# A change to a kernel

A Trainium2 kernel in Tile. Each change is traced through the code before it is run; then its result is given, and at the end why.

## The inputs

From the reference program:

~~~python
kernel_name = 'mk_decoder_postln_d1_seqx_r4_461b4e'
~~~

The reference program's inputs, by name, type and shape:

~~~text
x: float32 [8, 256, 256]
ctx_1024: float32 [8, 256, 256]
L0_attn_diff: float32 [4, 256, 256]
L0_attn_h_in_proj_w: float32 [1024, 256]
L0_attn_h_conv_w: float32 [512, 4]
L0_attn_h_conv_b: float32 [512]
L0_attn_h_x_proj_w: float32 [48, 512]
L0_attn_h_dt_proj_w: float32 [512, 16]
L0_attn_h_dt_proj_b: float32 [512]
L0_attn_h_A_log: float32 [512, 16]
L0_attn_h_D_param: float32 [512]
L0_attn_h_out_proj_w: float32 [256, 512]
L0_attn_d_in_proj_w: float32 [1024, 256]
L0_attn_d_conv_w: float32 [512, 4]
L0_attn_d_conv_b: float32 [512]
L0_attn_d_x_proj_w: float32 [48, 512]
L0_attn_d_dt_proj_w: float32 [512, 16]
L0_attn_d_dt_proj_b: float32 [512]
L0_attn_d_A_log: float32 [512, 16]
L0_attn_d_D_param: float32 [512]
L0_attn_d_out_proj_w: float32 [256, 512]
L0_xattn_Wq: float32 [256, 256]
L0_xattn_bq: float32 [256]
L0_xattn_Wk: float32 [256, 256]
L0_xattn_bk: float32 [256]
L0_xattn_Wv: float32 [256, 256]
L0_xattn_bv: float32 [256]
L0_xattn_Wo: float32 [256, 256]
L0_xattn_bo: float32 [256]
L0_xattn_W1: float32 [256, 1024]
L0_xattn_b1: float32 [1024]
L0_xattn_W2: float32 [1024, 256]
L0_xattn_b2: float32 [256]
L0_xattn_ln1_g: float32 [256]
L0_xattn_ln1_b: float32 [256]
L0_xattn_ln2_g: float32 [256]
L0_xattn_ln2_b: float32 [256]
L0_ffn_router_w: float32 [160, 256]
L0_ffn_expert_bias: float32 [160]
L0_ffn_w_gate: float32 [160, 128, 256]
L0_ffn_w_down: float32 [160, 256, 128]
L0_ffn_w_gate_shared: float32 [128, 256]
L0_ffn_w_down_shared: float32 [256, 128]
~~~

## The kernel

This version passes the check below. Parts that the changes do not touch are left out, as marked.

~~~python
from contextlib import ExitStack
import concourse.bass as bass
import concourse.tile as tile
from concourse import mybir
from concourse.bass_types import dram_disjoint_views
from concourse.masks import make_identity
from concourse._compat import with_exitstack
F32 = mybir.dt.float32
AF = mybir.ActivationFunctionType
ALU = mybir.AluOpType
AX = mybir.AxisListType
P = 128
B, S, D = 8, 256, 256
KD = D // P
TT = S // P
DI = 512
KI = DI // P
NS = 16
RK = 16
NTAP = 4
FF = 1024
KF = FF // P
NE = 160
TOPK = 8
ROUTED_SCALE = 2.5
EPS = 1e-5
NG = 4
LEAD = 3
# ... lines 29 to 39 stand in the diff
C_DTB = C_CONVB + KI
C_D = C_DTB + KI
C_ALOG = C_D + KI
C_BQ = C_ALOG + KI * NS
# ... lines 44 to 52 left out
def decoder_layer(
# ... lines 54 to 70 left out
    shared: bass.AP,
    out: bass.AP,
):
    nc = tc.nc
# ... lines 75 to 80 stand in the diff
    make_identity(nc, ident)
    eps = keep.tile([P, 1], F32, name="eps")
# ... lines 83 to 105 stand in the diff
    nc.vector.memset(ones, 1.0)
    before_me = keep.tile([P, P], F32, name="before_me")
    nc.gpsimd.affine_select(
        out=before_me, in_=ones, pattern=[[1, P]], compare_op=ALU.is_gt, fill=0.0, base=0, channel_multiplier=-1
# ... lines 110 to 117 stand in the diff
        rs = small.tile([P, TT], F32, tag="rs", name=f"rs_{name}")
        nm = small.tile([P, TT], F32, tag="nm", name=f"nm_{name}")
        nb = small.tile([P, TT], F32, tag="nb", name=f"nb_{name}")
        for c in range(TT):
# ... lines 122 to 127 stand in the diff
        for c in range(TT):
            nc.scalar.activation(nb[:, c : c + 1], nm[:, c : c + 1], AF.Identity, scale=rs[:, c : c + 1])
        return rs, nb
    def layernorm(dst, src, name):
        rs, nb = scaling(src, name)
        for c in range(TT):
            nc.scalar.activation(
                dst[:, c, :], src[:, c, :], AF.Identity, bias=nb[:, c : c + 1], scale=rs[:, c : c + 1]
            )
    def turned(src, name):
        pt = bank(f"pt_{name}").rearrange("p (k t) -> p k t", k=KD)
        for k in range(KD):
            for c in range(TT):
                nc.tensor.transpose(pt[:, k, c * P : (c + 1) * P], src[:, c, k * P : (k + 1) * P], ident)
        return pt
    def mid(row, n):
# ... lines 144 to 159 stand in the diff
            return t
        def load_x(b):
            xt = m2.tile([P, KD, S], F32, tag="xt", name=f"xt_{b}")
# ... lines 163 to 177 left out
        rt_sb = weight(router, KD, NE, "rt_sb")
        none = wts.tile([P, D], F32, name="none")
        nc.gpsimd.memset(none, BIG)
# ... lines 181 to 193 stand in the diff
        diag = wts.tile([P, KI, P], F32, name="diag")
        for k in range(KI):
            nc.vector.tensor_scalar_mul(diag[:, k, :], ident, cv[:, C_D + k : C_D + k + 1])
# ... lines 197 to 201 left out
        def head(b, xt, made):
            u = m1.tile([P, KI, S], F32, tag="u", name=f"u_{b}")
            sz = m2.tile([P, KI, S], F32, tag="sz", name=f"sz_{b}")
# ... lines 205 to 213 left out
            for j in range(KI // 2):
                pj = projected(j)
                yield
                for e in range(2):
                    k = 2 * j + e
                    nc.scalar.activation(
                        u[:, k, :], pj[:, e, :], AF.Identity, bias=cv[:, C_CONVB + k : C_CONVB + k + 1],
                        scale=cv[:, C_CONVW + (k + 1) * NTAP - 1 : C_CONVW + (k + 1) * NTAP],
# ... lines 222 to 231 left out
                    if e == 0:
                        yield
            for j in range(KI // 2):
# ... lines 235 to 243 stand in the diff
            yield
            xd = m2.tile([RK + 2 * NS, S], F32, tag="xd", name=f"xd_{b}")
            nc.scalar.copy(xd, px[: RK + 2 * NS, :S])
# ... lines 247 to 263 left out
            nc.scalar.activation(e, v, AF.Abs)
            yield
            nc.scalar.activation(e, e, AF.Exp, scale=-1.0)
# ... lines 267 to 275 stand in the diff
            nc.vector.scalar_tensor_tensor(delta, v, 0.0, delta, ALU.max, ALU.add)
            du = m2.tile([P, KI, S], F32, tag="du", name=f"du_{b}")
            nc.gpsimd.tensor_mul(du, delta, u)
# ... lines 279 to 289 left out
        def decays(b, n, made):
            for k in range(KI):
                nc.scalar.activation(
                    decay[k // 2][:, k % 2, 1:], made["delta"][:, k, 1:], AF.Exp,
                    scale=na[:, k * NS + n : k * NS + n + 1],
                )
        def scans(b, n, made):
            gf = made.pop(n)
            for j in range(KI // 2):
                part = slice(j * NT, (j + 1) * NT)
# ... lines 300 to 302 left out
        def output(b, n, made):
# ... lines 304 to 308 left out
            if n == 0:
                made["ya"] = [acc.tile([P, NT], F32, tag="acc", name=f"ya_{b}_{j}") for j in range(KI // 2)]
# ... lines 311 to 319 left out
        def rest(b, sz, ya):
# ... lines 321 to 367 left out
            pt = turned(x1, f"x1_{b}")
# ... lines 369 to 371 left out
            pq = projected(wq, x1t, "qt")
# ... lines 373 to 384 left out
            yield
            yield
            scale = 1.0 / 16.0
# ... lines 388 to 393 stand in the diff
                nc.scalar.activation(
                    prob[:, c, :], psc[:, c, :], AF.Exp, bias=top[:, c : c + 1], scale=scale,
                    accum_out=total[:, c : c + 1],
# ... lines 397 to 399 left out
            pt = turned(prob, f"prob_{b}")
# ... lines 401 to 411 left out
            at = a1.tile([P, KD, S], F32, tag="x1t", name=f"at_{b}")
# ... lines 413 to 431 left out
            for k in range(KD):
                nc.scalar.activation(
                    x2t[:, k, :], pt[:, k, :], AF.Identity, bias=cv[:, C_H1 + k : C_H1 + k + 1],
                    scale=cv[:, C_G1 + k : C_G1 + k + 1],
# ... lines 436 to 438 left out
            ht = a1.tile([P, KF, S], F32, tag="ht", name=f"ht_{b}")
            for j in range(KF // 2):
                ph = bank(f"ph_{b}_{j}").rearrange("p (e t) -> p e t", e=2)
# ... lines 442 to 464 left out
            nc.gpsimd.tensor_add(x2, x2, x1)
            yield
            yield
# ... lines 468 to 473 stand in the diff
            yield
            xt = x3_t[:, :, b * S : (b + 1) * S]
            nc.scalar.copy(xt, pt)
            pl = bank(f"pl_{b}")[:, : TT * NE].rearrange("p (c e) -> p c e", c=TT)
            for c in range(TT):
                for k in range(KD):
                    nc.tensor.matmul(
                        pl[:, c, :], xt[:, k, c * P : (c + 1) * P], rt_sb[:, k, :], start=(k == 0), stop=(k == KD - 1)
                    )
# ... lines 483 to 490 stand in the diff
            best = small.tile([P, TT, TOPK], F32, tag="best", name=f"best_{b}")
            which = small.tile([P, TT, TOPK], mybir.dt.uint32, tag="which", name=f"which_{b}")
            whichf = small.tile([P, TT, TOPK], F32, tag="whichf", name=f"whichf_{b}")
            den = small.tile([P, TT], F32, tag="den", name=f"den_{b}")
# ... lines 495 to 504 left out
            pn = bank(f"pn_{b}")
            for c in range(TT):
                at = pn[:, c * NE : (c + 1) * NE]
                nc.tensor.matmul(at, before_me, chosen[:, c, :], start=True, stop=False)
                nc.tensor.matmul(at, ones, so_far, start=False, stop=True)
                nc.gpsimd.tensor_add(so_far, so_far, chosen[:, c, :])
# ... lines 511 to 519 stand in the diff
                nc.vector.scalar_tensor_tensor(key, at, 1.0, chosen[:, c, :], ALU.add, ALU.mult)
                nc.vector.max(place[:, c, :], key)
# ... lines 522 to 531 stand in the diff
                nc.vector.tensor_tensor(
                    match, ordered[:, c, :, None].to_broadcast([P, TOPK, TOPK]),
# ... lines 534 to 550 stand in the diff
        def go(stages):
            while stages:
                try:
                    return next(stages[0])
                except StopIteration:
                    stages.pop(0)
# ... lines 557 to 568 stand in the diff
                    if b + 1 < B:
                        heads.append(head(b + 1, load_x(b + 1), rows_made[b + 1]))
                    if b == 0:
# ... lines 572 to 584 left out
                if n == 0 and b > 0:
                    before = rows_made[b - 1]
# ... lines 587 to 592 left out
                output(b, n, made)
                go(rests)
                go(heads)
# ... lines 596 to 816 stand in the diff
        return np.asarray(inputs[name])
    def columns(v, width=1):
        return v.reshape(-1, P, width).transpose(1, 0, 2).reshape(P, -1)
# ... lines 820 to 859 left out
def kernel(**inputs):
# ... lines 861 to 864 left out
    for name, a in laid_out(inputs).items():
        arrays[f"in_{name}_dram"] = a
        args.append(
            nc.dram_tensor(f"in_{name}_dram", a.shape, mybir.dt.from_np(a.dtype), kind="ExternalInput").ap()
        )
    args.append(nc.dram_tensor("out_0_dram", (B, S, D), F32, kind="ExternalOutput").ap())
# ... lines 871 to 874 left out
~~~

## The check

Each version is built for the chip and then run in the instruction-level simulator with its race detector on. The run must end, and the outputs must be finite and agree with the reference within bounds. A version can fail by a data race, a semaphore race, a deadlock, NaN or inf, wrong values, a read of memory that it has not written, or a refusal by the build. The simulator fills memory that was never written with NaN and refuses most reads of bytes that still belong to an earlier tile. Tile gives a tile its slot at its first write; tiles of one tag take their slots in the order in which the code first writes them, while other ready work may be reordered; a deadlock over slots is found when the kernel is built.

## Change 1, to the kernel above

~~~diff
--- before.py
+++ after.py
@@ -29,11 +29,14 @@
 NT = 512
 T = B * S
 NTT = T // P
-NBLK = T * TOPK // P + NE
-QB = -(-NBLK // P)
-LANES = 8
-USUAL = T * TOPK // P + NE // 2 + LANES
 PER = T // P
+AFTER = B - 2
+FIRST = 68
+FEW = 32
+GROUP = P // FEW
+MOST = T * TOPK // P + NE
+USUAL = 64
+USUAL_FEW = 20
 BIG = float(1 << 20)
 C_CONVW = 0
 C_CONVB = C_CONVW + KI * NTAP
@@ -75,6 +78,7 @@
     PSUM = bass.MemoryType.PSUM
     keep = ctx.enter_context(tc.tile_pool(name="keep", bufs=1))
     pools = {}
+    blk = ctx.enter_context(tc.tile_pool(name="blk", bufs=1))
     small = ctx.enter_context(tc.tile_pool(name="small", bufs=4))
     dram = ctx.enter_context(tc.tile_pool(name="dram", bufs=1, space=bass.MemoryType.DRAM))
     ident = keep.tile([P, P], F32, name="ident")
@@ -83,23 +87,20 @@
     nc.vector.memset(eps, EPS)
     x3_t = keep.tile([P, KD, B * S], F32, name="x3_t")
     x3_d = dram.tile([T, D], F32, name="x3_d")
-    y_d = dram.tile([NBLK * P, D], F32, name="y_d")
-    tab_d = dram.tile([NE * T, 1], F32, name="tab_d")
+    x3a_d = dram.tile([AFTER * S, D], F32, name="x3a_d")
+    y_d = dram.tile([T * TOPK, D], F32, name="y_d")
+    tab_d = dram.tile([NE * T, 2], F32, name="tab_d")
     tab_views = dram_disjoint_views(tab_d, NTT * TOPK)
-    wts_all = keep.tile([P, NTT, TOPK], F32, name="wts_all")
-    which_all = keep.tile([P, NTT, TOPK], F32, name="which_all")
-    place_all = keep.tile([P, NTT, TOPK], F32, name="place_all")
-    first_place = keep.tile([P, NE], F32, name="first_place")
-    nc.gpsimd.iota(first_place, pattern=[[T, NE]], base=0, channel_multiplier=0, allow_small_or_imprecise_dtypes=True)
+    y_views = dram_disjoint_views(y_d, FIRST + MOST + NE // GROUP)
+    pair_all = keep.tile([P, NTT, TOPK, 2], F32, name="pair_all")
     so_far = keep.tile([P, NE], F32, name="so_far")
     nc.gpsimd.iota(so_far, pattern=[[T // P, NE]], base=0, channel_multiplier=0, allow_small_or_imprecise_dtypes=True)
     tiny = keep.tile([P, 1], F32, name="tiny")
     nc.vector.memset(tiny, 1e-9)
     expert_no = keep.tile([P, NE], F32, name="expert_no")
     nc.gpsimd.iota(expert_no, pattern=[[1, NE]], base=0, channel_multiplier=0, allow_small_or_imprecise_dtypes=True)
-    pair_no = keep.tile([P, NTT, TOPK], F32, name="pair_no")
     nc.gpsimd.iota(
-        pair_no, pattern=[[P * TOPK, NTT], [1, TOPK]], base=0, channel_multiplier=TOPK,
+        pair_all[:, :, :, 0], pattern=[[P * TOPK, NTT], [1, TOPK]], base=0, channel_multiplier=TOPK,
         allow_small_or_imprecise_dtypes=True,
     )
     ones = keep.tile([P, P], F32, name="ones")
@@ -110,8 +111,12 @@
     )
     def bank(name):
         return pools["ps"].tile([P, NT], F32, tag="ps", name=name)
-    def exps():
-        return nc.scalar.preload_act_table_set("natural_log_exp_and_others")
+    loaded = [""]
+    def tables(name):
+        if loaded[0] != name:
+            nc.scalar.preload_act_table_set(name)
+        loaded[0] = name
+    EXPS = "natural_log_exp_and_others"
     def scaling(src, name):
         st = small.tile([P, TT, 6], F32, tag="st", name=f"st_{name}")
         mv = small.tile([P, TT, 2], F32, tag="mv", name=f"mv_{name}")
@@ -122,6 +127,7 @@
             nc.vector.bn_stats(st[:, c, :], src[:, c, :])
         for c in range(TT):
             nc.vector.bn_aggr(mv[:, c, :], st[:, c, :])
+        tables(EXPS)
         nc.scalar.activation(rs, mv[:, :, 1], AF.Ln, bias=eps)
         nc.scalar.activation(rs, rs, AF.Exp, scale=-0.5)
         nc.scalar.activation(nm, mv[:, :, 0], AF.Identity, scale=-1.0)
@@ -144,16 +150,17 @@
         return row[:, None, :].to_broadcast([P, n, row.shape[-1]])
     with ExitStack() as first:
         wts = first.enter_context(tc.tile_pool(name="wts", bufs=1))
-        m1 = first.enter_context(tc.tile_pool(name="m1", bufs=1))
-        m2 = first.enter_context(tc.tile_pool(name="m2", bufs=2))
-        m3 = first.enter_context(tc.tile_pool(name="m3", bufs=3))
-        m4 = first.enter_context(tc.tile_pool(name="m4", bufs=4))
         pools["ps"] = first.enter_context(tc.tile_pool(name="ps_front", bufs=2, space=PSUM))
-        acc = first.enter_context(tc.tile_pool(name="acc_front", bufs=2, space=PSUM))
-        held = first.enter_context(tc.tile_pool(name="held", bufs=1, space=PSUM))
         a1 = first.enter_context(tc.tile_pool(name="a1", bufs=1))
         a2 = first.enter_context(tc.tile_pool(name="a2", bufs=2))
         dr = first.enter_context(tc.tile_pool(name="dr", bufs=2, space=bass.MemoryType.DRAM))
+        scan = first.enter_context(ExitStack())
+        m1 = scan.enter_context(tc.tile_pool(name="m1", bufs=1, side="right"))
+        m2 = scan.enter_context(tc.tile_pool(name="m2", bufs=2, side="right"))
+        m3 = scan.enter_context(tc.tile_pool(name="m3", bufs=3, side="right"))
+        m4 = scan.enter_context(tc.tile_pool(name="m4", bufs=4, side="right"))
+        acc = scan.enter_context(tc.tile_pool(name="acc_front", bufs=2, space=PSUM, side="right"))
+        held = scan.enter_context(tc.tile_pool(name="held", bufs=1, space=PSUM, side="right"))
         def weight(src, k, n, name):
             t = wts.tile([P, k, n], F32, name=name)
             nc.sync.dma_start(t, src.rearrange("(k p) n -> p k n", p=P))
@@ -181,13 +188,10 @@
         def fill():
             w = none.shape[-1]
             v = tab_d.rearrange("(i p n) o -> p i (n o)", p=P, n=w // 2)
-            nc.sync.dma_start(v, none[:, None, : w // 2].to_broadcast([P, NE * T * 2 // (P * w), w // 2]))
-            nc.sync.dma_start(
-                y_d[USUAL * P :, :].rearrange("(p a n) d -> p a (n d)", p=P, n=w // D),
-                none[:, None, :].to_broadcast([P, (NBLK - USUAL) * D // w, w]),
-            )
+            nc.sync.dma_start(v, none[:, None, :].to_broadcast([P, NE * T * 2 // (P * w), w]))
+            nc.sync.dma_start(y_d[0:1, :], none[0:1, :])
         na = wts.tile([P, KI * NS], F32, name="na")
-        exps()
+        tables(EXPS)
         nc.scalar.activation(na, cv[:, C_ALOG : C_ALOG + KI * NS], AF.Exp)
         nc.vector.tensor_scalar_mul(na, na, -1.0)
         hb = rv[:, R_H1 : R_H1 + D]
@@ -235,9 +239,10 @@
                 pz = projected(KI // 2 + j)
                 yield
                 nc.scalar.copy(sz[:, 2 * j : 2 * j + 2, :], pz)
+            tables("silu_and_others")
             nc.scalar.activation(u, u, AF.Silu)
             nc.scalar.activation(sz, sz, AF.Silu)
-            exps()
+            tables(EXPS)
             px = bank(f"px_{b}")
             for k in range(KI):
                 nc.tensor.matmul(px[: RK + 2 * NS, :S], xp_sb[:, k, :], u[:, k, :], start=(k == 0), stop=(k == KI - 1))
@@ -267,9 +272,9 @@
             nc.scalar.activation(delta, e, AF.Identity, bias=ones[:, 0:1])
             yield
             nc.vector.scalar_tensor_tensor(e, delta, 1.0, e, ALU.subtract, ALU.subtract)
-            nc.scalar.preload_act_table_set("natural_log")
+            tables("natural_log")
             nc.scalar.activation(delta, delta, AF.Ln)
-            exps()
+            tables(EXPS)
             nc.gpsimd.tensor_sub(delta, delta, e)
             yield
             yield
@@ -388,6 +393,7 @@
             top = small.tile([P, TT], F32, tag="top", name=f"top_{b}")
             nc.vector.tensor_reduce(top, psc, AX.X, ALU.max)
             nc.scalar.activation(top, top, AF.Identity, scale=-scale)
+            tables(EXPS)
             total = small.tile([P, TT], F32, tag="total", name=f"total_{b}")
             prob = a1.tile([P, TT, S], F32, tag="prob", name=f"prob_{b}")
             for c in range(TT):
@@ -468,6 +474,8 @@
             x3 = a1.tile([P, TT, D], F32, tag="x2t", name=f"x3_{b}")
             layernorm(x3, x2, f"x3_{b}")
             nc.sync.dma_start(x3_d[b * S : (b + 1) * S, :].rearrange("(c p) d -> p c d", p=P), x3)
+            if b < AFTER:
+                nc.sync.dma_start(x3a_d[b * S : (b + 1) * S, :].rearrange("(c p) d -> p c d", p=P), x3)
             yield
             yield
             pt = turned(x3, f"x3_{b}")
@@ -483,8 +491,9 @@
             yield
             pr = a1.tile([P, TT, NE], F32, tag="pr", name=f"pr_{b}")
             nc.vector.tensor_add(pr, pl, mid(rv[:, R_EB : R_EB + NE], TT))
+            tables("sigmoid_and_others")
             nc.scalar.activation(pr, pr, AF.Sigmoid)
-            exps()
+            tables(EXPS)
             yield
             yield
             chosen = a1.tile([P, TT, NE], F32, tag="chosen", name=f"chosen_{b}")
@@ -511,9 +520,10 @@
             nc.vector.reciprocal(den, den)
             yield
             yield
-            place = place_all[:, b * TT : (b + 1) * TT, :]
+            place = small.tile([P, TT, TOPK], F32, tag="place", name=f"place_{b}")
             placei = small.tile([P, TT, TOPK], mybir.dt.int32, tag="placei", name=f"placei_{b}")
             expert = small.tile([P, TT, TOPK], mybir.dt.int32, tag="expert", name=f"expert_{b}")
+            ordered = small.tile([P, TT, TOPK], F32, tag="ordered", name=f"ordered_{b}")
             for c in range(TT):
                 at = pn[:, c * NE : (c + 1) * NE]
                 key = a1.tile([P, NE], F32, tag="key", name=f"key_{b}_{c}")
@@ -522,10 +532,7 @@
             nc.vector.tensor_scalar_add(place, place, -1.0)
             nc.vector.tensor_copy(placei, place)
             nc.vector.tensor_single_scalar(expert, placei, T.bit_length() - 1, op=ALU.logical_shift_right)
-            ordered = which_all[:, b * TT : (b + 1) * TT, :]
             nc.vector.tensor_copy(ordered, expert)
-            scattered.append(scatter(b, placei))
-            yield
             for c in range(TT):
                 i = b * TT + c
                 match = a1.tile([P, TOPK, TOPK], F32, tag="match", name=f"match_{b}_{c}")
@@ -534,17 +541,20 @@
                     whichf[:, c, None, :].to_broadcast([P, TOPK, TOPK]), ALU.is_equal,
                 )
                 nc.vector.tensor_mul(match, match, best[:, c, None, :].to_broadcast([P, TOPK, TOPK]))
-                nc.vector.tensor_reduce(wts_all[:, i, :], match, AX.X, ALU.add)
+                w = small.tile([P, TOPK], F32, tag="w", name=f"w_{b}_{c}")
+                nc.vector.tensor_reduce(w, match, AX.X, ALU.add)
                 nc.vector.tensor_scalar(
-                    wts_all[:, i, :], wts_all[:, i, :], den[:, c : c + 1], ROUTED_SCALE, ALU.mult, ALU.mult
+                    pair_all[:, i, :, 1], w, den[:, c : c + 1], ROUTED_SCALE, ALU.mult, ALU.mult
                 )
+            scattered.append(scatter(b, placei))
+            yield
         def scatter(b, placei):
             for c in range(TT):
                 for j in range(TOPK):
                     i = b * TT + c
                     nc.gpsimd.indirect_dma_start(
                         out=tab_views[i * TOPK + j], out_offset=bass.IndirectOffsetOnAxis(ap=placei[:, c, j : j + 1], axis=0),
-                        in_=pair_no[:, i, j : j + 1], in_offset=None,
+                        in_=pair_all[:, i, j, :], in_offset=None,
                     )
                     if j % 2:
                         yield
@@ -557,12 +567,139 @@
         rows_made = [{} for _ in range(B)]
         heads, rests, scattered = [], [], []
         E_ = mybir.EngineType
+        I32 = mybir.dt.int32
+        block_no = blk.tile([P, -(-MOST // P)], F32, name="block_no")
+        nc.gpsimd.iota(
+            block_no, pattern=[[P, block_no.shape[-1]]], base=0, channel_multiplier=1, allow_small_or_imprecise_dtypes=True
+        )
+        lists = {}
+        def counted(name, some):
+            total = bank(f"total_{name}")[:, :NE]
+            nc.tensor.matmul(total, ones, so_far, start=True, stop=True)
+            cnt = some([P, NE], "cnt", f"cnt_{name}")
+            nc.vector.scalar_tensor_tensor(cnt, expert_no, float(-T), total, ALU.mult, ALU.add)
+            return cnt
+        def upto(t, nblk):
+            nc.vector.tensor_tensor_scan(t, ones[:, 0:1].to_broadcast([P, NE]), nblk, 0.0, ALU.mult, ALU.add)
+            return t
+        def listed(name, q, ends, nblk, start, n, some, kept):
+            of = kept.tile([P, 1], F32, name=f"of_{name}_{q}")
+            pre = kept.tile([P, 1], F32, name=f"pre_{name}_{q}")
+            row = kept.tile([P, 1], F32, name=f"row_{name}_{q}")
+            rowi = kept.tile([P, 1], I32, name=f"rowi_{name}_{q}")
+            bn = block_no[:, q : q + 1]
+            junk = some([P, NE], "junk", f"ejunk_{name}_{q}")
+            nc.vector.tensor_scalar(junk, ends, bn, None, ALU.is_le, ALU.add, accum_out=of)
+            de = some([P, P], "de", f"de_{name}_{q}")
+            nc.vector.tensor_scalar_mul(de, ident, of)
+            pe = bank(f"pe_{name}_{q}")
+            nc.tensor.matmul(pe[:, :P], ones, de, start=True, stop=True)
+            experts_at = kept.tile([P, P], I32, name=f"experts_{name}_{q}")
+            nc.vector.tensor_copy(experts_at, pe[:, :P])
+            junk = some([P, NE], "junk", f"bjunk_{name}_{q}")
+            nc.vector.scalar_tensor_tensor(junk, ends, bn, nblk, ALU.is_le, ALU.mult, accum_out=pre)
+            nc.vector.tensor_sub(row, bn, pre)
+            if start is not None:
+                junk = some([P, NE], "junk", f"sjunk_{name}_{q}")
+                nc.vector.scalar_tensor_tensor(junk, expert_no, of, start, ALU.is_equal, ALU.mult, accum_out=pre)
+                nc.vector.tensor_add(row, row, pre)
+            nc.vector.scalar_tensor_tensor(row, of, float(T // n), row, ALU.mult, ALU.add)
+            nc.vector.tensor_copy(rowi, row)
+            yield
+            got = some([P, 2 * n], "got", f"got_{name}_{q}")
+            nc.vector.memset(got, BIG)
+            nc.gpsimd.indirect_dma_start(
+                out=got, out_offset=None, in_=tab_d.rearrange("(r n) o -> r (n o)", n=n),
+                in_offset=bass.IndirectOffsetOnAxis(ap=rowi, axis=0),
+                bounds_check=NE * T // n - 1, oob_is_err=False,
+            )
+            yield
+            yield
+            yield
+            pq = bank(f"pq_{name}_{q}")[:, : 2 * P].rearrange("p (o r) -> p o r", o=2)
+            for o in range(2):
+                nc.tensor.transpose(pq[:n, o, :], got[:, o::2], ident)
+            yield
+            per = P // n
+            pairs = kept.tile([P, P // per], I32, name=f"pairs_{name}_{q}")
+            wt = kept.tile([P, P // per], F32, name=f"wt_{name}_{q}")
+            tokens = kept.tile([P, P // per], I32, name=f"tokens_{name}_{q}")
+            for g in range(per):
+                nc.vector.tensor_copy(pairs[g * n : (g + 1) * n, :], pq[:n, 0, g::per])
+                nc.vector.tensor_copy(wt[g * n : (g + 1) * n, :], pq[:n, 1, g::per])
+            nc.vector.tensor_single_scalar(tokens, pairs, TOPK.bit_length() - 1, op=ALU.logical_shift_right)
+            lists[name, q] = experts_at, pairs, wt, tokens
+        def first_list():
+            room = m1.tile([P, KI * S], F32, tag="v", name="room")
+            at = {}
+            def some(shape, tag, name):
+                if tag not in at:
+                    at[tag] = sum(w for _, w in at.values()), shape[1]
+                return room[:, at[tag][0] : at[tag][0] + shape[1]]
+            whole, ends = some([P, NE], "whole", ""), some([P, NE], "ends", "")
+            wholei = blk.tile([P, NE], I32, name="wholei")
+            nc.vector.tensor_copy(wholei, counted("a", some))
+            nc.vector.tensor_single_scalar(wholei, wholei, P.bit_length() - 1, op=ALU.logical_shift_right)
+            nc.vector.tensor_copy(whole, wholei)
+            upto(ends, whole)
+            done = blk.tile([P, NE], F32, name="done")
+            nc.vector.tensor_sub(done, whole, ends)
+            nc.vector.tensor_scalar_add(done, done, float(FIRST))
+            nc.vector.scalar_tensor_tensor(done, done, 0.0, whole, ALU.max, ALU.min)
+            lists["done"] = done
+            yield
+            yield from listed("a", 0, ends, whole, None, P, some, blk)
+        def other_lists(kept, temps):
+            def some(shape, tag, name):
+                return temps.tile(shape, F32, tag=tag, name=name)
+            done = lists["done"]
+            cnt = counted("b", some)
+            nc.vector.scalar_tensor_tensor(cnt, done, float(-P), cnt, ALU.mult, ALU.add)
+            cnti, lefti = (kept.tile([P, NE], I32, name=n) for n in ("cnti", "lefti"))
+            whole, left, nblk, ends, few, few_ends, start = (
+                kept.tile([P, NE], F32, name=n)
+                for n in ("whole_b", "left", "nblk", "ends_b", "few", "few_ends", "start_c")
+            )
+            nc.vector.tensor_copy(cnti, cnt)
+            nc.vector.tensor_single_scalar(lefti, cnti, P - 1, op=ALU.bitwise_and)
+            nc.vector.tensor_single_scalar(cnti, cnti, P.bit_length() - 1, op=ALU.logical_shift_right)
+            nc.vector.tensor_copy(whole, cnti)
+            nc.vector.tensor_copy(left, lefti)
+            nc.vector.scalar_tensor_tensor(nblk, left, float(FEW), whole, ALU.is_gt, ALU.add)
+            upto(ends, nblk)
+            yield
+            lists["b"] = ends, nblk, done, P, some, kept
+            more = listed("b", 0, *lists["b"])
+            next(more)
+            nc.vector.tensor_single_scalar(few, left, 0.0, op=ALU.is_gt)
+            nc.vector.scalar_tensor_tensor(few, left, float(FEW), few, ALU.is_le, ALU.mult)
+            upto(few_ends, few)
+            nc.vector.tensor_add(start, done, whole)
+            nc.vector.tensor_scalar_mul(start, start, float(GROUP))
+            rest_of, few_rest = (kept.tile([P, 1], F32, name=n) for n in ("rest_of", "few_rest"))
+            nc.vector.tensor_scalar_add(rest_of, ends[:, NE - 1 : NE], float(-USUAL))
+            nc.vector.tensor_scalar_add(few_rest, few_ends[:, NE - 1 : NE], float(-USUAL_FEW * GROUP))
+            nc.vector.tensor_tensor(rest_of, rest_of, few_rest, ALU.max)
+            nc.vector.tensor_scalar(rest_of, rest_of, 0.0, 1.0, ALU.max, ALU.add)
+            resti = kept.tile([P, 1], I32, name="resti")
+            nc.vector.tensor_copy(resti, rest_of)
+            lists["more"] = resti
+            lists["c"] = few_ends, few, start, FEW, some, kept
+            few_more = listed("c", 0, *lists["c"])
+            next(few_more)
+            yield
+            while True:
+                a, c = next(more, 0), next(few_more, 0)
+                if a == 0 and c == 0:
+                    return
+                yield
         with tc.manual_schedule(engines={E_.PE, E_.Activation, E_.DVE, E_.Pool}):
             for _ in head(0, xt0, rows_made[0]):
                 pass
             nc.gpsimd.tensor_add(hb, hb, rv[:, R_B2 : R_B2 + D])
             steps = [(b, n) for b in range(B) for n in range(NS)]
             ahead = 0
+            listing = None
             for i, (b, n) in enumerate(steps):
                 made = rows_made[b]
                 if n == 0:
@@ -596,221 +733,208 @@
                 go(scattered)
                 if len(rests) > 1:
                     go(rests)
-            rests.append(rest(B - 1, made["sz"], made["ya"]))
-            while rests:
+                if b == AFTER + 1 and len(rests) == 1 and not scattered:
+                    listing = [first_list()] if listing is None else listing
+                    go(listing)
+            while listing:
+                go(listing)
+            while len(rests):
                 go(rests)
-            while scattered:
-                go(scattered)
-    I32 = mybir.dt.int32
-    blk = ctx.enter_context(tc.tile_pool(name="blk", bufs=1))
-    pools["ps"] = ctx.enter_context(tc.tile_pool(name="ps", bufs=4, space=PSUM))
-    acc = ctx.enter_context(tc.tile_pool(name="acc", bufs=4, space=PSUM))
-    b2 = ctx.enter_context(tc.tile_pool(name="b2", bufs=2))
-    b3 = ctx.enter_context(tc.tile_pool(name="b3", bufs=3))
-    b4 = ctx.enter_context(tc.tile_pool(name="b4", bufs=4))
-    sh = blk.tile([P, KD * P + D], F32, name="sh")
-    nc.sync.dma_start(sh, shared)
-    nblk = blk.tile([P, NE], F32, name="nblk")
-    nblki = blk.tile([P, NE], I32, name="nblki")
-    upto = blk.tile([P, NE], F32, name="upto")
-    total = bank("total")[:, :NE]
-    nc.tensor.matmul(total, ones, so_far, start=True, stop=True)
-    nc.vector.tensor_sub(nblk, total, first_place)
-    nc.vector.tensor_scalar_add(nblk, nblk, float(P - 1))
-    nc.vector.tensor_copy(nblki, nblk)
-    nc.vector.tensor_single_scalar(nblki, nblki, 7, op=ALU.logical_shift_right)
-    nc.vector.tensor_copy(nblk, nblki)
-    nc.vector.tensor_tensor_scan(upto, ones[:, 0:1].to_broadcast([P, NE]), nblk, 0.0, ALU.mult, ALU.add)
-    moved = blk.tile([P, NE], F32, name="moved")
-    nc.vector.tensor_sub(moved, upto, nblk)
-    nc.vector.scalar_tensor_tensor(moved, moved, float(P), first_place, ALU.mult, ALU.subtract)
-    slot = blk.tile([P, NTT, TOPK], F32, name="slot")
-    sloti = blk.tile([P, NTT, TOPK], I32, name="sloti")
-    turn = blk.tile([P, QB], I32, name="turn")
-    nc.gpsimd.iota(turn, pattern=[[P, QB]], base=0, channel_multiplier=1)
-    lanei = blk.tile([P, QB], I32, name="lanei")
-    nc.vector.tensor_single_scalar(lanei, turn, LANES - 1, op=ALU.bitwise_and)
-    nc.vector.tensor_single_scalar(turn, turn, LANES.bit_length() - 1, op=ALU.logical_shift_right)
-    step = blk.tile([P, QB], F32, name="step")
-    nc.vector.tensor_copy(step, turn)
-    block_no = blk.tile([P, QB], F32, name="block_no")
-    nc.vector.tensor_copy(block_no, lanei)
-    leni = blk.tile([P, 1], I32, name="leni")
-    lane_len = blk.tile([P, 1], F32, name="lane_len")
-    nc.vector.tensor_scalar_add(lane_len, upto[:, NE - 1 : NE], float(LANES - 1))
-    nc.vector.tensor_copy(leni, lane_len)
-    nc.vector.tensor_single_scalar(leni, leni, LANES.bit_length() - 1, op=ALU.logical_shift_right)
-    nc.vector.tensor_copy(lane_len, leni)
-    lane_ends = blk.tile([P, LANES], F32, name="lane_ends")
-    for i in range(LANES):
-        nc.vector.tensor_scalar_mul(lane_ends[:, i : i + 1], lane_len, float(i + 1))
-    nc.vector.scalar_tensor_tensor(
-        block_no, block_no, lane_len, step, ALU.mult, ALU.add
-    )
-    past = blk.tile([P, QB], F32, name="past")
-    nc.vector.tensor_scalar(past, step, lane_len, float(2 * NBLK), ALU.is_ge, ALU.mult)
-    nc.vector.tensor_add(block_no, block_no, past)
-    of_expert = blk.tile([P, QB], F32, name="of_expert")
-    row = blk.tile([P, QB], F32, name="row")
-    rowi = blk.tile([P, QB], I32, name="rowi")
-    for q in range(QB):
-        junk = b2.tile([P, NE], F32, tag="junk", name=f"bjunk_{q}")
-        nc.vector.scalar_tensor_tensor(
-            junk, upto, block_no[:, q : q + 1], nblk, ALU.is_le, ALU.mult, accum_out=row[:, q : q + 1]
-        )
-        junk = b2.tile([P, NE], F32, tag="junk", name=f"ejunk_{q}")
-        nc.vector.tensor_scalar(
-            junk, upto, block_no[:, q : q + 1], None, ALU.is_le, ALU.add, accum_out=of_expert[:, q : q + 1]
-        )
-    nc.vector.tensor_sub(row, block_no, row)
-    nc.vector.scalar_tensor_tensor(row, of_expert, float(PER), row, ALU.mult, ALU.add)
-    nc.vector.tensor_copy(rowi, row)
-    pairs = blk.tile([P, QB * P], I32, name="pairs")
-    tokens = blk.tile([P, QB * P], I32, name="tokens")
-    experts_at = blk.tile([P, QB * P], I32, name="experts_at")
-    of_row = blk.tile([P, QB * P], F32, name="of_row")
-    for q in range(QB):
-        got = b2.tile([P, P], F32, tag="got", name=f"got_{q}")
-        nc.vector.memset(got, BIG)
-        nc.gpsimd.indirect_dma_start(
-            out=got, out_offset=None, in_=tab_d.rearrange("(r n) o -> r (n o)", n=P),
-            in_offset=bass.IndirectOffsetOnAxis(ap=rowi[:, q : q + 1], axis=0),
-            bounds_check=NE * PER - 1, oob_is_err=False,
-        )
-        pq = bank(f"pq_{q}")
-        nc.tensor.transpose(pq[:, :P], got, ident)
-        nc.vector.tensor_copy(pairs[:, q * P : (q + 1) * P], pq[:, :P])
-        de = b2.tile([P, P], F32, tag="de", name=f"de_{q}")
-        nc.vector.tensor_scalar_mul(de, ident, of_expert[:, q : q + 1])
-        pe = bank(f"pe_{q}")
-        nc.tensor.matmul(pe[:, :P], ones, de, start=True, stop=True)
-        nc.vector.tensor_copy(of_row[:, q * P : (q + 1) * P], pe[:, :P])
-    nc.vector.tensor_single_scalar(tokens, pairs, 3, op=ALU.logical_shift_right)
-    same = blk.tile([P, QB * P], F32, name="same")
-    nc.vector.memset(same[:, :LANES], 0.0)
-    nc.vector.tensor_tensor(same[:, LANES:], of_row[:, LANES:], of_row[:, : QB * P - LANES], ALU.is_equal)
-    nc.vector.scalar_tensor_tensor(of_row, same, float(NE), of_row, ALU.mult, ALU.max)
-    nc.vector.tensor_copy(experts_at, of_row)
-    we = [blk.tile([P, KD * P + D], F32, name=f"we{i}") for i in range(LANES)]
-    xg = [blk.tile([P, D], F32, name=f"xg{i}") for i in range(LANES)]
-    for t in xg:
-        nc.gpsimd.memset(t, 0.0)
-    diags = blk.tile([P, NTT, TOPK, P], F32, name="diags")
-    hs = blk.tile([P, T], F32, name="hs")
-    def fetch(i):
-        w = we[i % LANES]
-        ev = nc.values_load(
-            experts_at[0:1, i : i + 1], engines=[mybir.EngineType.SP], min_val=0, max_val=NE - 1,
-            skip_runtime_bounds_check_because="the number past the last expert makes the DMA skip",
-        )
-        nc.sync.dma_start(
-            w, experts[bass.ds(ev, 1), :, :].rearrange("o p n -> p (o n)"),
-            bounds_check="skip_entire_dma",
-        )
-        nc.gpsimd.indirect_dma_start(
-            out=xg[i % LANES], out_offset=None, in_=x3_d,
-            in_offset=bass.IndirectOffsetOnAxis(ap=tokens[:, i : i + 1], axis=0),
-            bounds_check=T - 1, oob_is_err=False,
-        )
-    def block(i):
-        w = we[i % LANES]
-        x = xg[i % LANES]
-        pt = bank(f"bt_{i}")[:, : KD * P]
-        for k in range(KD):
-            nc.tensor.transpose(pt[:, k * P : (k + 1) * P], x[:, k * P : (k + 1) * P], ident)
-        xt = b3.tile([P, KD * P], F32, tag="bx", name=f"bx_{i}")
-        nc.vector.tensor_copy(xt, pt)
-        ph = bank(f"bh_{i}")[:, :P]
-        for k in range(KD):
-            nc.tensor.matmul(
-                ph, w[:, k * P : (k + 1) * P], xt[:, k * P : (k + 1) * P], start=(k == 0), stop=(k == KD - 1)
+            before = rows_made[B - 1]
+            rests.append(rest(B - 1, before["sz"], before["ya"]))
+            for _ in range(3):
+                next(rests[0])
+            scan.close()
+            bx = ctx.enter_context(tc.tile_pool(name="bx", bufs=3, side="right"))
+            bo = ctx.enter_context(tc.tile_pool(name="bo", bufs=6, side="right"))
+            bw = ctx.enter_context(tc.tile_pool(name="bw", bufs=1, side="right"))
+            kept = ctx.enter_context(tc.tile_pool(name="kept", bufs=1, side="right"))
+            temps = ctx.enter_context(tc.tile_pool(name="temps", bufs=2, side="right"))
+            bp = ctx.enter_context(tc.tile_pool(name="bp", bufs=2, space=PSUM, side="right"))
+            NW, NX = 12, 8
+            we = [bw.tile([P, KD * P + D], F32, name=f"we{i}") for i in range(NW)]
+            xg = [bw.tile([P, D], F32, name=f"xg{i}") for i in range(NX)]
+            for t in xg:
+                nc.gpsimd.memset(t, 0.0)
+            sh = bw.tile([P, KD * P + D], F32, name="sh")
+            nc.sync.dma_start(sh, shared)
+            used = [0, 0]
+            under = {}
+            def needs(turn):
+                return GROUP if turn[0] == "c" else 1
+            def fetch(turn):
+                kind, i = turn
+                cols = P // GROUP if kind == "c" else P
+                experts_at, pairs, wt, tokens = lists[kind, i // cols]
+                i %= cols
+                ws = []
+                for g in range(needs(turn)):
+                    w = we[used[0] % NW]
+                    used[0] += 1
+                    k = i * GROUP + g if kind == "c" else i
+                    ev = nc.values_load(
+                        experts_at[0:1, k : k + 1], engines=[E_.SP], min_val=0, max_val=NE - 1,
+                        skip_runtime_bounds_check_because="the number past the last expert makes the DMA skip",
+                    )
+                    nc.sync.dma_start(
+                        w, experts[bass.ds(ev, 1), :, :].rearrange("o p n -> p (o n)"),
+                        bounds_check="skip_entire_dma",
+                    )
+                    ws.append(w)
+                xi = xg[used[1] % NX]
+                used[1] += 1
+                src = x3a_d if kind == "a" else x3_d
+                nc.gpsimd.indirect_dma_start(
+                    out=xi, out_offset=None, in_=src,
+                    in_offset=bass.IndirectOffsetOnAxis(ap=tokens[:, i : i + 1], axis=0),
+                    bounds_check=src.shape[0] - 1, oob_is_err=False,
+                )
+                under[turn] = dict(ws=ws, x=xi, pairs=pairs[:, i : i + 1], wt=wt[:, i : i + 1])
+            def turn_x(turn):
+                t = under[turn]
+                name = f"{turn[0]}_{turn[1]}"
+                pt = bp.tile([P, NT], F32, tag="bt", name=f"bt_{name}")[:, : KD * P]
+                for k in range(KD):
+                    nc.tensor.transpose(pt[:, k * P : (k + 1) * P], t["x"][:, k * P : (k + 1) * P], ident)
+                t["xt"] = bx.tile([P, KD * P], F32, tag="bx", name=f"bx_{name}")
+                nc.vector.tensor_copy(t["xt"], pt)
+            def inner(turn):
+                t = under[turn]
+                name = f"{turn[0]}_{turn[1]}"
+                ph = bp.tile([P, NT], F32, tag="bh", name=f"bh_{name}")[:, :P]
+                n = P // needs(turn)
+                for g, w in enumerate(t["ws"]):
+                    for k in range(KD):
+                        nc.tensor.matmul(
+                            ph[:, g * n : (g + 1) * n], w[:, k * P : (k + 1) * P],
+                            t["xt"][:, k * P + g * n : k * P + (g + 1) * n], start=(k == 0), stop=(k == KD - 1),
+                        )
+                t["g"] = bx.tile([P, P], F32, tag="bg", name=f"bg_{name}")
+                tables("silu_and_others")
+                nc.scalar.activation(t["g"], ph, AF.Silu)
+            def outer(turn, odd):
+                t = under[turn]
+                name = f"{turn[0]}_{turn[1]}"
+                py = bp.tile([P, NT], F32, tag="by", name=f"by_{name}")[:, :D]
+                n = P // needs(turn)
+                for g, w in enumerate(t["ws"]):
+                    nc.tensor.matmul(
+                        py[g * n : (g + 1) * n, :], t["g"][:, g * n : (g + 1) * n], w[:, KD * P :], start=True, stop=True
+                    )
+                t["y"] = bo.tile([P, D], F32, tag="bo", name=f"bo_{name}")
+                if odd:
+                    nc.scalar.activation(t["y"], py, AF.Identity, scale=t["wt"])
+                else:
+                    nc.vector.tensor_scalar_mul(t["y"], py, t["wt"])
+            def store(turn):
+                t = under.pop(turn)
+                kind, i = turn
+                view = i + {"a": 0, "b": FIRST, "c": FIRST + MOST}[kind]
+                nc.gpsimd.indirect_dma_start(
+                    out=y_views[view], out_offset=bass.IndirectOffsetOnAxis(ap=t["pairs"], axis=0),
+                    in_=t["y"], in_offset=None, bounds_check=T * TOPK - 1, oob_is_err=False,
+                )
+            def go_through(turns, between):
+                n = len(turns)
+                fetched = 0
+                for s in range(-2, n + 1):
+                    while fetched < min(n, max(s, 0) + NX - 1) and (
+                        sum(needs(t) for t in turns[max(s, 0) : fetched + 1]) <= NW
+                    ):
+                        fetch(turns[fetched])
+                        fetched += 1
+                    if 0 <= s + 2 < n:
+                        turn_x(turns[s + 2])
+                    if 0 <= s + 1 < n:
+                        inner(turns[s + 1])
+                    if 0 <= s < n:
+                        outer(turns[s], s % 2)
+                    if 0 <= s - 1 < n:
+                        store(turns[s - 1])
+                    between(s)
+            usual = [("a", i) for i in range(FIRST)] + [("b", i) for i in range(USUAL)]
+            usual += [("c", i) for i in range(USUAL_FEW)]
+            chain = [rests, scattered, [other_lists(kept, temps)]]
+            links = 35 + TT * TOPK // 2 + 8
+            gone = [0]
+            def sums(b):
+                if b % 2 == 0:
+                    t0 = b * S
+                    ph = bank(f"sh_{b}")
+                    for k in range(KD):
+                        nc.tensor.matmul(
+                            ph, sh[:, k * P : (k + 1) * P], x3_t[:, k, t0 : t0 + NT], start=(k == 0), stop=(k == KD - 1)
+                        )
+                    tables("silu_and_others")
+                    hs = temps.tile([P, NT], F32, tag="hs", name=f"hs_{b}")
+                    nc.scalar.activation(hs, ph, AF.Silu)
+                    lists["hs"] = hs
+                    yield
+                pn = bank(f"yn_{b}").rearrange("p (c d) -> p c d", c=TT)
+                for c in range(TT):
+                    i = (b % 2) * TT + c
+                    nc.tensor.matmul(pn[:, c, :], lists["hs"][:, i * P : (i + 1) * P], sh[:, KD * P :], start=True, stop=True)
+                yield
+                part = lists["base"][:, b * TT : (b + 1) * TT, :]
+                nc.vector.tensor_add(part, part, pn)
+                yield
+            summing = []
+            def beside(s):
+                if s < 0:
+                    return
+                gone[0] += 1
+                want = links * gone[0] / (FIRST - NX - 4)
+                while gone_links[0] < want and any(chain):
+                    for stages in chain:
+                        if stages:
+                            go(stages)
+                            break
+                    gone_links[0] += 1
+                if s == FIRST - NX - 2:
+                    for stages in chain:
+                        while stages:
+                            go(stages)
+                    first.close()
+                    tail = ctx.enter_context(tc.tile_pool(name="tail", bufs=1))
+                    pools["ps"] = ctx.enter_context(tc.tile_pool(name="ps", bufs=2, space=PSUM))
+                    base = tail.tile([P, NTT, D], F32, name="base")
+                    nc.sync.dma_start(base, x3_d.rearrange("(i p) d -> p i d", p=P))
+                    lists["base"] = base
+                if s >= FIRST:
+                    if (s - FIRST) % 2 == 0 and not summing and len(summed) < B:
+                        summing.append(sums(len(summed)))
+                        summed.append(0)
+                    go(summing)
+            summed, gone_links = [], [0]
+            go_through(usual, beside)
+            while summing or len(summed) < B:
+                if not summing:
+                    summing.append(sums(len(summed)))
+                    summed.append(0)
+                go(summing)
+    loaded[0] = ""
+    more = nc.values_load(lists["more"][0:1, 0:1], min_val=1, max_val=MOST + NE)
+    with tc.If(more > 1):
+        with tc.manual_schedule(engines={E_.PE, E_.Activation, E_.DVE, E_.Pool}):
+            for kind in ("b", "c"):
+                for q in range(1, -(-MOST // P) if kind == "b" else -(-NE // P)):
+                    for _ in listed(kind, q, *lists[kind]):
+                        pass
+            turns = [("b", i) for i in range(USUAL, MOST)] + [("c", i) for i in range(USUAL_FEW, NE // GROUP)]
+            go_through(turns, lambda s: None)
+    loaded[0] = ""
+    y8s = ctx.enter_context(tc.tile_pool(name="y8s", bufs=3))
+    with tc.manual_schedule(engines={E_.PE, E_.Activation, E_.DVE, E_.Pool}):
+        for b in range(B):
+            y8 = y8s.tile([P, TT, TOPK, D], F32, tag="y8", name=f"y8_{b}")
+            nc.sync.dma_start(
+                y8, y_d[b * S * TOPK : (b + 1) * S * TOPK, :].rearrange("(c p j) d -> p c j d", p=P, j=TOPK)
             )
-        g = b3.tile([P, P], F32, tag="bg", name=f"bg_{i}")
-        nc.scalar.activation(g, ph, AF.Silu)
-        py = acc.tile([P, NT], F32, tag="acc", name=f"by_{i}")[:, :D]
-        nc.tensor.matmul(py, g, w[:, KD * P :], start=True, stop=True)
-        y = b4.tile([P, D], F32, tag="bo", name=f"bo_{i}")
-        if i % 2:
-            nc.scalar.copy(y, py)
-        else:
-            nc.vector.tensor_copy(y, py)
-        nc.sync.dma_start(y_d[i * P : (i + 1) * P, :], y)
-    def slots():
-        lo = blk.tile([P, NTT * TOPK], I32, name="lo")
-        bi = blk.tile([P, NTT * TOPK], I32, name="bi")
-        bf = blk.tile([P, NTT * TOPK], F32, name="bf")
-        lane = blk.tile([P, NTT * TOPK], F32, name="lane")
-        flat = sloti.rearrange("p i j -> p (i j)")
-        nc.vector.tensor_copy(flat, slot.rearrange("p i j -> p (i j)"))
-        nc.vector.tensor_single_scalar(lo, flat, P - 1, op=ALU.bitwise_and)
-        nc.vector.tensor_single_scalar(bi, flat, P.bit_length() - 1, op=ALU.logical_shift_right)
-        nc.vector.tensor_copy(bf, bi)
-        nc.vector.tensor_scalar(lane, bf, lane_ends[:, 0:1], None, ALU.is_ge)
-        for i in range(1, LANES - 1):
-            nc.vector.scalar_tensor_tensor(lane, bf, lane_ends[:, i : i + 1], lane, ALU.is_ge, ALU.add)
-        jump = blk.tile([P, 1], F32, name="jump")
-        nc.vector.tensor_scalar(jump, lane_len, float(-LANES), 1.0, ALU.mult, ALU.add)
-        nc.vector.tensor_scalar_mul(lane, lane, jump)
-        nc.vector.scalar_tensor_tensor(bf, bf, float(LANES), lane, ALU.mult, ALU.add)
-        lof = lane
-        nc.vector.tensor_copy(lof, lo)
-        nc.vector.scalar_tensor_tensor(bf, bf, float(P), lof, ALU.mult, ALU.add)
-        nc.vector.tensor_copy(flat, bf)
-    def aside(i):
-        for j in range(TOPK):
-            nc.vector.tensor_scalar_mul(diags[:, i, j, :], ident, wts_all[:, i, j : j + 1])
-            junk = b2.tile([P, NE], F32, tag="junk", name=f"sjunk_{i}_{j}")
-            nc.vector.scalar_tensor_tensor(
-                junk, expert_no, which_all[:, i, j : j + 1], moved, ALU.is_equal, ALU.mult,
-                accum_out=slot[:, i, j : j + 1],
-            )
-        nc.vector.tensor_add(slot[:, i, :], slot[:, i, :], place_all[:, i, :])
-        if i % 4 == 0:
-            ph = bank(f"sh_{i}")
-            t0 = i * P
-            for k in range(KD):
-                nc.tensor.matmul(
-                    ph, sh[:, k * P : (k + 1) * P], x3_t[:, k, t0 : t0 + NT], start=(k == 0), stop=(k == KD - 1)
-                )
-            nc.scalar.activation(hs[:, t0 : t0 + NT], ph, AF.Silu)
-    for i in range(LANES - 1):
-        fetch(i)
-    for i in range(USUAL):
-        if i + LANES - 1 < USUAL:
-            fetch(i + LANES - 1)
-        block(i)
-        if i % 8 == 4 and i // 8 < NTT:
-            aside(i // 8)
-        if i == 8 * NTT:
-            slots()
-    more = nc.values_load(leni[0:1, 0:1], min_val=1, max_val=NBLK // LANES)
-    with tc.If(more > USUAL // LANES):
-        for i in range(USUAL, USUAL + LANES - 1):
-            fetch(i)
-        for i in range(USUAL, NBLK):
-            if i + LANES - 1 < NBLK:
-                fetch(i + LANES - 1)
-            block(i)
-    tc.keep_in_program_order(exps())
-    for b in range(B):
-        xs = b2.tile([P, TT, D], F32, tag="xs", name=f"xs_{b}")
-        nc.sync.dma_start(xs, x3_d[b * S : (b + 1) * S, :].rearrange("(c p) d -> p c d", p=P))
-        on = b2.tile([P, TT, D], F32, tag="on", name=f"on_{b}")
-        pn = acc.tile([P, NT], F32, tag="acc", name=f"yn_{b}").rearrange("p (c d) -> p c d", c=TT)
-        for c in range(TT):
-            i = b * TT + c
-            y8 = b4.tile([P, TOPK, D], F32, tag="y8", name=f"y8_{i}")
-            for j in range(TOPK):
-                nc.gpsimd.indirect_dma_start(
-                    out=y8[:, j, :], out_offset=None, in_=y_d,
-                    in_offset=bass.IndirectOffsetOnAxis(ap=sloti[:, i, j : j + 1], axis=0),
-                )
-            nc.tensor.matmul(pn[:, c, :], hs[:, i * P : (i + 1) * P], sh[:, KD * P :], start=True, stop=False)
-            for j in range(TOPK):
-                nc.tensor.matmul(pn[:, c, :], diags[:, i, j, :], y8[:, j, :], start=False, stop=(j == TOPK - 1))
-        nc.vector.tensor_add(xs, xs, pn)
-        layernorm(on, xs, f"on_{b}")
-        nc.sync.dma_start(out[b].rearrange("(c p) d -> p c d", p=P), on)
+            on = y8s.tile([P, TT, D], F32, tag="on", name=f"on_{b}")
+            nc.vector.tensor_reduce(on, y8.rearrange("p c j d -> p c d j"), AX.X, ALU.add)
+            nc.vector.tensor_add(on, on, lists["base"][:, b * TT : (b + 1) * TT, :])
+            layernorm(on, on, f"on_{b}")
+            nc.sync.dma_start(out[b].rearrange("(c p) d -> p c d", p=P), on)
 def laid_out(inputs):
     import numpy as np
     def get(name):
~~~

### Trace

1. Hunks in order.
   - Constants: `AFTER=6`, `FIRST=68`, `FEW=32`, `GROUP=4`, `MOST=2048*8/128+160=288`, `USUAL=64`, `USUAL_FEW=20`.
   - Pools and DRAM: `blk` opens early; `x3a_d` [1536,256], `y_d` [16384,256], `tab_d` [327680,2], 396 `y_views`, `pair_all`.
   - `tables()` replaces `exps()` and skips repeated loads.
   - The scan pools move to `side="right"` under `scan`, closed early.
   - `fill()` writes pairs of BIG and one row of `y_d`.
   - The router stage uses small tiles `place`, `ordered`, `w`, and scatters [P,2].
   - New function `counted` and new generators `listed`, `first_list`, `other_lists`.
   - The block phase is rewritten (kinds a, b, c) beside the last `rest`, and so are the overflow `If` and the final loop; `sums` is new.

2. Fill. `w=256`, so `n=w//2=128` and `(n o)=256`; `i=327680/16384=20`. The source broadcast is `NE*T*2/(P*w)=655360/32768=20`. The shapes agree. `pair_all[:, :, :, 0]` comes from iota and column 1 from the `tensor_scalar` before `scattered.append`, so both columns exist before the scatter.

3. Does list "a" count exactly batches 0 to 5? `counted` runs at `b == AFTER + 1 and len(rests) == 1 and not scattered`. `rest(5)` has then added its `so_far` and its scatters are issued. `rest(6)` must not yet have added batch 6. It starts around step n=0 of b=7 and receives few stages before the older `rest` is gone, while `so_far` lies late in it.
   A second question: does the condition become true before n=15? If not, `listing` stays None, `while listing` skips, and `lists["a", 0]` is missing at the first fetch. That depends on the number of yields in `rest`, most of which lie in lines left out, as do lines 587 to 592. This stays open.

4. The room tile. `room` has 1024 columns. `some` hands out whole 160, ends 160, cnt 160, junk 160, de 128, got 256, which is 1024 exactly. `got` takes columns 768 to 1023. No overrun. It reuses tag "v" of `m1` after the last head, and `while listing` drains its readers before `scan.close()`.

5. List arithmetic.
   - `done=min(max(FIRST-(ends-whole),0),whole)` counts blocks per expert among the first 68.
   - For b, `cnt-128*done` splits into whole blocks and `left`; a remainder above 32 becomes a block, otherwise a "few" group.
   - Row for c: `of*64 + (done+whole)*4 + (bn-pre)`, in 32-entry rows, which matches `float(T // n)=64`.
   - Past the end, `of=160` gives a row of at least `NE*T//n`; the bounds check skips it and `got` stays BIG from the memset.
   - BIG gives pair 2^20 > 16383 and token 2^17, so both the gather and the store skip that row.

6. Transposes and copies. `got[:, o::2]` is [128,n], its output `pq[:n, o, :]`. With n=32, `pairs[g*32:(g+1)*32, :]` has 32 columns and `pq[:n, 0, g::4]` has 32 columns. These are single-input VectorE reads of PSUM starting at quadrant boundaries; the Trainium skill's PSUM page permits VectorE reads of PSUM.

7. Ring slots in `go_through`.
   - At s=-2, turns 0 to 6 are fetched. At s=30 the bound is 37, so turn 36 goes into `xg[4]`, last used by turn 28, whose `turn_x` was at s=26.
   - The weight window `turns[s:fetched+1]` keeps at most 12 slots, and turns before s have finished `outer`.
   - In the c part, three turns of 4 make 12, so turn s+2 is always in before `turn_x`. At the last trip s=n only `store(n-1)` runs.
   - Turn 68 (b0) is fetched when 68 < s+7, at s=62, and the chain was drained at s=58, so `lists["b",0]` exists. The c lists exist then too.

8. Is a weight slot read before its first write? A skipped DMA leaves `w` as it was. The first 12 a-turns need real experts, meaning at least 12 whole blocks among 96 blocks' worth of pairs. That rests on the router's skew; `FIRST=68` fits only a strongly skewed one. Near-uniform routing would leave whole counts at zero and slots unwritten. The data are not printed, so this is a risk, not a finding.

9. PSUM.
   - After `scan.close`, `bp` has bt, bh, by at 2 each, 6 banks, plus 2 in `ps_front`: 8. After `first.close`, `ps` takes 2.
   - In `inner`, each group finishes its k loop before the next `start` in that bank; the Trainium skill's PSUM page says `first_mm` clears bits, not data, so earlier columns stay.
   - In `outer`, the four c groups write partitions 32g of one bank, distinct quadrants, with start and stop both set. The TensorE page allows 0/32/64/96.

10. Could the two `ps` banks deadlock? `pq` is held over one yield. In `other_lists`, `pq_b_0` and `pq_c_0` are live together, 2 of 2, and both are read in the next stage before another bank is taken. `chain` drains `rests` first, then `scattered`, then the lists, so they do not mix. In b=7 the listing takes the place of the heads, now empty; `rest` banks visible in the code are used one at a time. In `sums`, `ph` is read before `pn` is taken.

11. DRAM order. Gather "a" reads all of `tab_d`; scatters of batches 6 and 7 write its views later, and Tile tracks write-after-read. `x3a_d` holds batches 0 to 5, so tokens below 1536 are in bounds. Store views: c uses 356+i up to 395, within 396. Each pair lies in exactly one block, so every `y_d` row is stored once, or by the `If` when `more > 1`.

12. Scan pools closed early. `rest(7)` has run three stages; `sz` and `ya` must be consumed by then. Lines 321 to 367 are left out, so whether later stages allocate from `m1` to `m4` is not visible.

13. Tail. `y8` rows are `(c*128+p)*8+j`, matching the iota `i*1024+p*8+j`. The weight was applied in `outer`, so a plain sum over j is right. `base` is x3 plus the shared expert; `on` is normalised in place per c after its statistics. The reduce has three free dimensions.

14. Tables. Every block ending in silu leaves `loaded` as silu; `scaling`, the softmax and the sigmoid call `tables` before their functions. The first phase restores EXPS within each stage. `loaded` is reset around the `If`.

15. Space. Right side: we 24 KiB, xg 8, sh 2, bx 4.5, bo 6, temps about 10, kept about 16, near 70 KiB, in place of the scan pools. Tail: 16 for `base` plus 54 for `y8s`, with about 25 for keep, blk and small. That is near 165 KiB of about 208. Before the close the growth is about 3 KiB in `blk` against removed `keep` tiles; the total cannot be formed.

16. Weighing. No printed line gives a certain fault. The open risks are the start of `listing` (step 3), where its never starting would be a build failure, and `rest` outliving the scan pools (step 12), likely a build failure too, then unwritten weights (step 8). The riskiest new access is the a-list gather of `tab_d`, closed by `not scattered` together with tracked dependencies. The forecast is a pass.

Verdict before the run: it passes the check (chance of passing: 70 in 100).

### Result

The version passed the check. It also gave the right result on a Trainium2 chip.

## Why change 1 passed

A near version deadlocked:

~~~text
DeadlockException: Deadlock detected!
Tile ht_6_4573 (needed by I-4598, InstActivation from kernel.py::457) is waiting for a slot of tag 'ht' of pool 'a1' (bufs=1); all of that tag's slots are held by room_4579.
Tile ph_6_2_4611 (needed by I-4612, InstMatmult from kernel.py::450) is waiting for a slot of tag 'ps' of pool 'ps_front' (bufs=2); all of that tag's slots are held by ph_6_0_4574, ph_6_1_4600.
If the tiles on a line above must be live at the same time, raise bufs= for their tag or give some of them another tag.
  line 994, in kernel: with tile.TileContext(nc) as tc:
~~~

From that version to this one:

~~~diff
--- before.py
+++ after.py
@@ -190,4 +190,5 @@
             v = tab_d.rearrange("(i p n) o -> p i (n o)", p=P, n=w // 2)
             nc.sync.dma_start(v, none[:, None, :].to_broadcast([P, NE * T * 2 // (P * w), w]))
+            nc.sync.dma_start(y_d[0:1, :], none[0:1, :])
         na = wts.tile([P, KI * NS], F32, name="na")
         tables(EXPS)
@@ -630,5 +631,5 @@
             lists[name, q] = experts_at, pairs, wt, tokens
         def first_list():
-            room = a1.tile([P, KF * S], F32, tag="ht", name="room")
+            room = m1.tile([P, KI * S], F32, tag="v", name="room")
             at = {}
             def some(shape, tag, name):
~~~

The easiest place to break was the scratch tile of `first_list`. The listing runs during batch 7, between stages of `rest(6)`, under `manual_schedule` of PE, Activation, DVE and Pool.

The near version's `room = a1.tile([P, KF * S], F32, tag="ht", name="room")` shared a one-slot tag with the `ht` tile of `rest`. Its message shows `ht_6_4573` waiting at I-4598 while `room_4579` holds that slot. The tile call for `ht_6` came first, but Tile gives the slot at the first write, and `room` was written first. I-4598 therefore could not run. Likely it is the reader of `ph_6_0`, so `ph_6_0_4574` and `ph_6_1_4600` kept both `ps` banks and I-4612 stalled on PE. Likely the later uses of `room`, its transposes among them, stood behind that stalled work, so the slot was never freed.

This version writes `room = m1.tile([P, KI * S], F32, tag="v", name="room")`. The other line that differs, the DMA into `y_d[0:1, :]`, takes no slot of `ht` or `ps`, the two tags in the message. Heads are appended only `if b + 1 < B`, so no later head needs that tag. `while listing: go(listing)` issues every remaining listing stage before `scan.close()`. The deciding rule, a slot handed over at first write and held until its accessors finish, comes from the stated slot rule and the message.

The trace in hindsight. Step 4 decided it: it placed `room` in `m1`'s "v" after the last head and closed on `while listing`. It did not ask what `rest(6)` needed at that time. Its sums recount: 4 x 160 + 128 + 256 = 1024 columns, and 68 + 288 + 40 = 396 views.

Steps 3, 8 and 12 were left open, on left-out lines or unprinted data. The near message already shows that the listing started in the loop, since it names `room_4579` and `first_list()` is called only there. That `room_4579` follows `ht_6_4573` shows that `rest(6)` had by then reached the tile call of `ht`, which the printed order of `rest` puts before its update of `so_far`. The pass settles that the needed lists existed, that no unwritten weights were read on this data, and that three stages of the last `rest` sufficed before `scan.close()`. Other routing was not run.

To carry over. When a generator's scratch tile borrows a one-slot tag, list every other generator interleaved with it and check that none first writes that tag before the scratch's last reader is issued in program order.
